# A change to a kernel

A Trainium2 kernel in raw Bass. Each change is traced through the code before it is run; then its result is given, and at the end why.

## The inputs

From the reference program:

~~~python
kernel_name = 'mk_decoder_postln_d2_seqx_r8_01f5c1'
~~~

The reference program's inputs, by name, type and shape:

~~~text
x: float32 [32, 128, 128]
ctx_1024: float32 [32, 128, 128]
L0_attn_Wq: float32 [24, 128]
L0_attn_Wk: float32 [24, 128]
L0_attn_Wv: float32 [128, 128]
L0_attn_Wo: float32 [128, 128]
L0_attn_scale: float32 []
L0_xattn_ln_gamma: float32 [128]
L0_xattn_ln_beta: float32 [128]
L0_xattn_w_q: float32 [128, 1024]
L0_xattn_w_kv: float32 [128, 2048]
L0_xattn_w_out: float32 [1024, 128]
L0_xattn_b_out: float32 [128]
L0_xattn_gate: float32 [1]
L0_ffn_router_w: float32 [128, 8]
L0_ffn_gate_proj: float32 [8, 128, 352]
L0_ffn_up_proj: float32 [8, 128, 352]
L0_ffn_down_proj: float32 [8, 352, 128]
L1_attn_W_in: float32 [400, 128]
L1_attn_conv_w: float32 [384, 4]
L1_attn_conv_b: float32 [384]
L1_attn_A_param: float32 [16]
L1_attn_dt_bias: float32 [16]
L1_attn_W_out: float32 [128, 128]
L1_xattn_Wq_c: float32 [128, 128]
L1_xattn_bq_c: float32 [128]
L1_xattn_Wk_s: float32 [128, 128]
L1_xattn_bk_s: float32 [128]
L1_xattn_Wv_s: float32 [128, 128]
L1_xattn_bv_s: float32 [128]
L1_xattn_Wq_s: float32 [128, 128]
L1_xattn_bq_s: float32 [128]
L1_xattn_Wk_c: float32 [128, 128]
L1_xattn_bk_c: float32 [128]
L1_xattn_Wv_c: float32 [128, 128]
L1_xattn_bv_c: float32 [128]
L1_xattn_Wg: float32 [128, 256]
L1_xattn_bg: float32 [128]
L1_ffn_Wr: float32 [128, 8]
L1_ffn_br: float32 [8]
L1_ffn_W1: float32 [8, 128, 512]
L1_ffn_b1: float32 [8, 512]
L1_ffn_W2: float32 [8, 512, 128]
L1_ffn_b2: float32 [8, 128]
~~~

## The kernel

This version passes the check below. Parts that the changes do not touch are left out, as marked.

~~~python
from contextlib import ExitStack
import numpy as np
import concourse.bass as bass
from concourse import mybir
F32 = mybir.dt.float32
F32R = mybir.dt.float32r
BF16 = mybir.dt.bfloat16
I32 = mybir.dt.int32
U32 = mybir.dt.uint32
ALU = mybir.AluOpType
ACT = mybir.ActivationFunctionType
AX = mybir.AxisListType
NB = 32
HB = 16
NT = 39
EPS = 1e-5
NEG = -1e38
WE = 1152
WF = 1030
# ... lines 20 to 63 left out
class Prog:
# ... lines 65 to 68 left out
    def add(self, eng, fn, wait, inc, step=1):
        waits = []
        for t in wait:
            if t is not None and self.seen.get((eng, t[0]), 0) < t[1]:
                self.seen[(eng, t[0])] = t[1]
                waits.append(t)
        if inc is not None:
            inc = (inc.split(".")[0] if step == 1 else inc) + "." + eng
        if inc is not None and inc not in self.sems:
            self.sems[inc] = self.ctx.enter_context(self.nc.semaphore(inc.replace(".", "_")))
            self.count[inc] = 0
        self.q[eng].append((waits, fn, inc, step))
        if inc is None:
            return None
        self.count[inc] += step
        return (inc, self.count[inc])
    def play(self, eng, e):
        for waits, fn, inc, step in self.q[eng]:
            for n, v in waits:
                e.wait_ge(self.sems[n], v)
            ins = fn(e)
            if inc is not None:
                ins.then_inc(self.sems[inc], step)
def build(nc, a, out, stop="F"):
    with ExitStack() as ctx:
        P = Prog(nc, ctx)
        def mm(o, lhsT, rhs, start=True, stop=True, wait=(), inc=None):
            return P.add("pe", lambda e: e.matmul(o, lhsT, rhs, start=start, stop=stop,
                                                  skip_group_check=True), wait, inc)
        def tp(o, i, wait=(), inc=None):
            return P.add("pe", lambda e: e.transpose(o, i, ident), wait, inc)
        def tt(o, x, y, op, wait=(), inc=None, eng="dve"):
            return P.add(eng, lambda e: e.tensor_tensor(o, x, y, op), wait, inc)
        def ts(o, x, s1, s2, op0, op1=None, wait=(), inc=None, eng="dve"):
            if op1 is None:
                return P.add(eng, lambda e: e.tensor_scalar(o, x, s1, None, op0), wait, inc)
            return P.add(eng, lambda e: e.tensor_scalar(o, x, s1, s2, op0, op1), wait, inc)
        def stt(o, x, s, y, op0, op1, wait=(), inc=None):
            return P.add("dve", lambda e: e.scalar_tensor_tensor(out=o, in0=x, scalar=s, in1=y, op0=op0, op1=op1),
                         wait, inc)
        def red(o, x, op, wait=(), inc=None, neg=False):
            return P.add("dve", lambda e: e.tensor_reduce(o, x, AX.X, op, negate=neg), wait, inc)
        def scan(o, x, y, wait=(), inc=None):
            return P.add("dve", lambda e: e.tensor_tensor_scan(o, x, y, 0.0, ALU.mult, ALU.add), wait, inc)
        def cp(o, x, wait=(), inc=None, eng="dve"):
            if eng == "act":
                return P.add("act", lambda e: e.activation(o, x, ACT.Copy), wait, inc)
            return P.add(eng, lambda e: e.tensor_copy(o, x), wait, inc)
        def rcp(o, x, wait=(), inc=None):
            return P.add("dve", lambda e: e.reciprocal(o, x), wait, inc)
        def act(o, x, f, wait=(), inc=None, bias=0.0, scale=1.0, accum=None):
            if accum is None:
                return P.add("act", lambda e: e.activation(o, x, f, bias=bias, scale=scale), wait, inc)
            return P.add("act", lambda e: e.activation(o, x, f, bias=bias, scale=scale, accum_out=accum), wait, inc)
        def fill(o, v, wait=(), inc=None, eng="dve"):
            return P.add(eng, lambda e: e.memset(o, v), wait, inc)
        def dma(o, x, wait=(), inc=None, eng="sp"):
            return P.add(eng, lambda e: e.dma_start(o, x), wait, inc, 16)
        top = [nc.sbuf_base + (-nc.sbuf_base) % 64]
        def at(name, cols, dt=F32, off=None):
            size = cols * (2 if dt == BF16 else 4)
            size += -size % 64
            if off is None:
                off = top[0]
                top[0] += size
            return nc.alloc_sbuf_tensor_at(name, [128, cols], dt, offset=off)
# ... lines 135 to 138 left out
        X = at("X", NB * 128)[:, :].rearrange("p (b c) -> p b c", b=NB)
        r0 = top[0]
# ... lines 141 to 150 left out
        r1 = region(8 * WE)
# ... lines 152 to 154 left out
        XR = [at(f"XR{i}", 512, F32R, off=r1 + 4096 + 2048 * i)[:, :].rearrange("p (k n) -> p k n", k=2) for i in range(2)]
        CR = [at(f"CR{i}", 512, F32R, off=r1 + 8192 + 2048 * i)[:, :].rearrange("p (k n) -> p k n", k=2) for i in range(2)]
        WCt = at("WCt", 8 * WE, off=r1)[:, :]
# ... lines 158 to 162 left out
        WFt = at("WFt", 8 * WF, off=r2)[:, :]
        r3 = region(2048 + 1024 + 1024)
        AL = at("AL", 2048, F32R, off=r3)[:, :].rearrange("p (h c) -> p h c", h=16)
        WVB = at("WVB", 1024, off=r3 + 8192)[:, :]
        WVL = at("WVL", 1024, F32R, off=r3 + 8192)[:, :]
        WOB = at("WOB", 1024, off=r3 + 12288)[:, :].rearrange("p (k c) -> p k c", k=8)
        r4 = region(256 * 3 + 256 + 2 * 1024 + 4 * 256)
        WQA = at("WQA", 256, off=r4)[:, :].rearrange("p (t c) -> p t c", t=2)
        WKA = at("WKA", 256, off=r4 + 1024)[:, :].rearrange("p (t c) -> p t c", t=2)
        WVA = at("WVA", 256, off=r4 + 2048)[:, :]
        AHI = at("AHI", 2048, F32R, off=r4 + 8192)[:, :].rearrange("p (h c) -> p h c", h=16)
        WOA = at("WOA", 256, off=r4 + 3072)[:, :].rearrange("p (t c) -> p t c", t=2)
        QA = [at(f"QA{i}", 1024, F32R, off=r2 + 16384 + 4096 * i)[:, :].rearrange("p (t n) -> p t n", t=2) for i in range(2)]
        VA = [at(f"VA{i}", 256, off=r2 + 24576 + 1024 * i)[:, :] for i in range(4)]
        PP = [at(f"PP{i}", 512)[:, :].rearrange("p (j s) -> p j s", j=4) for i in range(4)]
        PP += [at(f"PP{i}", 512, off=r2 + 28672 + 2048 * (i - 4))[:, :].rearrange("p (j s) -> p j s", j=4) for i in (4, 5)]
        depth = {"A": 6, "B": 4, "E": 4}
        PT = [at(f"PT{i}", 512)[:, :].rearrange("p (j s) -> p j s", j=4) for i in range(3)]
        o_ot = top[0]
        OT = [at(f"OT{i}", 1024)[:, :] for i in range(2)]
        SM = at("SM", 24)[:, :].rearrange("p (k j) -> p k j", k=6)
        MX = at("MX", 24)[:, :].rearrange("p (k j) -> p k j", k=6)
        RS = at("RS", 24)[:, :].rearrange("p (k j) -> p k j", k=6)
        ST = [at(f"ST{i}", 8)[:, :] for i in range(12)]
        MV = [at(f"MV{i}", 4)[:, :] for i in range(12)]
        XH = [at(f"XH{i}", 128)[:, :] for i in range(4)]
        SW = at("SW", 16)[:, :]
        o_bt = top[0]
        BT = at("BT", 128)[:, :]
        BTZ = at("BTZ", 128)[:, :]
        RTE = at("RTE", 360)[:, :]
        PS = [ctx.enter_context(nc.psum_tensor(f"bank{i}", [128, 512], F32)) for i in range(8)]
        bank = [t[:, :] for t in PS]
        rel = {}
        def last(key):
            return rel.get(key, [])
        WQR = at("WQR", 128, off=r3 + 12288)[:, :]
        t_kon0 = dma(KON[0:128, 0:C_N0], a["kon"][:, 0:C_N0], inc="ld.kon0", eng="act")
        t_par = dma(PAR[:, 0:S_N], a["par"], inc="ld.par")
        t_wqr = dma(WQR[0:24, :], a["wqr"], inc="ld.wqr")
        t_wk = dma(WKA, a["wk"], inc="ld.wk")
        t_kon1 = dma(KON[:, C_N0:C_N1], a["kon"][:, C_N0:C_N1], inc="ld.kon1", eng="act")
        t_wv = dma(WVA, a["wv"], inc="ld.wv", eng="act")
        t_xt, t_x = [], []
        for c in range(8):
            t_xt.append(dma(XT[:, 512 * c:512 * c + 512], a["xT"][:, 512 * c:512 * c + 512], inc=f"ld.xt{c}"))
            if c == 0:
                t_wo = dma(WOA, a["wo"], inc="ld.wo")
                t_bo = dma(BT, a["bo"], inc="ld.bo")
            t_x.append(dma(X[:, 4 * c:4 * c + 4, :], a["x"][:, 4 * c:4 * c + 4, :], inc=f"ld.x{c}"))
# ... lines 213 to 216 left out
        t_mf = stt(MF[0:24, :], KON[0:24, C_E:C_E + 256], PAR[0:24, S_SCALE:S_SCALE + 1],
                   KON[0:24, C_DD:C_DD + 256], ALU.mult, ALU.add, wait=[t_par, t_kon0], inc="A.mf")
        t = mm(bank[7][:, 0:256], WQR[0:24, :], MF[0:24, :], wait=[t_mf, t_wqr], inc="A.wq")
        t_wq = cp(WQA, bank[7][:, 0:256].rearrange("p (t c) -> p t c", t=2), wait=[t], inc="A.wqc")
        rel["Y"] = [t_wq]
        t_mfr = t
        cp(identb, ident, wait=[t_kon1], inc="k.bf")
# ... lines 224 to 227 left out
        def ln_stats(z, wait):
            k = nln[0] % 12
            nln[0] += 1
            t = P.add("dve", lambda e: e.bn_stats(ST[k][:, 0:6], z), list(wait) + last(("ln", k)), "ln.st")
            t = P.add("dve", lambda e: e.bn_aggr(MV[k][:, 0:2], ST[k][:, 0:6]), [t], "ln.ag")
            t = ts(MV[k][:, 2:3], MV[k][:, 1:2], EPS, None, ALU.add, wait=[t], inc="ln.ep")
            t = tt(MV[k][:, 3:4], MV[k][:, 2:3], SW[:, 0:1], ALU.pow, wait=[t, t_sw], inc="ln.pw", eng="pool")
            return k, t
        def ln_apply(o, z, st, wait, inc):
            k, t = st
            t = ts(o, z, MV[k][:, 0:1], MV[k][:, 3:4], ALU.subtract, ALU.mult, wait=list(wait) + [t], inc=inc)
# ... lines 239 to 393 left out
        tB = {}
# ... lines 395 to 432 left out
        NU = 2 * NB
# ... lines 434 to 443 left out
        for i in range(NA):
# ... lines 445 to 465 left out
            if i - 1 in sched:
                fn, c, t = sched[i - 1]
                (A_k2 if fn is A_k else A_q2)(c, t)
            if i in sched:
                fn, c, t = sched[i]
# ... lines 471 to 563 left out
        POS = [at(f"POS{h}", 32, I32, off=r4 + 5120 + 128 * h)[:, :].rearrange("p (k b) -> p k b", k=2)
               for h in range(2)]
        WR = [at(f"WR{h}", 32, off=r4 + 5376 + 128 * h)[:, :].rearrange("p (k b) -> p k b", k=2) for h in range(2)]
        TE = [at(f"TE{h}", 40, I32, off=r4 + 5632 + 192 * h)[:, :] for h in range(2)]
# ... lines 568 to 570 left out
        XS = [at(f"XS{k}", 128, off=r4 + 11264 + 512 * k)[:, :] for k in range(4)]
        YS = [at(f"YS{k}", 128, off=r4 + 13312 + 512 * k)[:, :] for k in range(4)]
        XST = [at(f"XST{k}", 128, off=r4 + 15360 + 512 * k)[:, :] for k in range(2)]
        NTI = at("NTI", 8, I32)[:, :]
        xs = [nc.dram_tensor(f"xs{h}", [NT * 128, 128], F32, kind="Internal").ap() for h in range(2)]
        ys = [nc.dram_tensor(f"ys{h}", [NT * 128, 128], F32, kind="Internal").ap() for h in range(2)]
# ... lines 577 to 579 left out
        tC = {}
        def route(h):
# ... lines 582 to 592 left out
            g = tt(t1, s, wide(m1), ALU.subtract, wait=[g], inc=n)
# ... lines 594 to 598 left out
            for oh, m, v in ((oh1, mp, mv), (oh2, m2, mv2)):
                src = p if oh is oh1 else t1
                if oh is oh2:
                    g = stt(RW[3], RW[1], -2.0, RW[0], ALU.mult, ALU.add, wait=[g], inc=n)
# ... lines 603 to 605 left out
                g = tt(t2, src, wide(m), ALU.is_equal, wait=[g], inc=n)
                yield
                g = tt(t2, t2, e8, ALU.mult, wait=[g], inc=n)
# ... lines 609 to 611 left out
                g = tt(oh, t2, wide(v), ALU.is_equal, wait=[g], inc=n)
                yield
            g = tt(MB, RW[1], RW[2], ALU.add, wait=[g], inc=n)
# ... lines 615 to 620 left out
            g = cp(excl, bank[m][:, 0:128], wait=[g, k], inc=n)
            g = cp(eb(cnt), bank[m][:, 128:256].rearrange("p (b e) -> p e b", e=8), wait=[g], inc=n)
            rel[("M", m)] = [g]
            yield
            g = tt(den, mp, m2, ALU.add, wait=[g], inc=n)
            g = rcp(RV[:, 6, :], den, wait=[g], inc=n)
            yield
            g = tt(WR[h][:, 0, :], mp, RV[:, 6, :], ALU.mult, wait=[g], inc=n)
            g = tt(WR[h][:, 1, :], m2, RV[:, 6, :], ALU.mult, wait=[g], inc=n)
# ... lines 630 to 632 left out
            g = tt(off, incl, cnt, ALU.subtract, wait=[g], inc=n)
            yield
            nt, tend, tst = (RV[:, k, 0:8] for k in (7, 8, 9))
            g = ts(NTI, eb(incl)[:, :, HB - 1], 127.0, None, ALU.add, wait=[g], inc=n)
            yield
            g = ts(NTI, NTI, 7, None, ALU.logical_shift_right, wait=[g], inc=n)
            g = cp(nt, NTI, wait=[g], inc=n)
            yield
            g = scan(tend, KON[:, C_ONE:C_ONE + 8], nt, wait=[g], inc=n)
            g = tt(tst, tend, nt, ALU.subtract, wait=[g], inc=n)
            yield
            g = ts(tst, tst, 128.0, None, ALU.mult, wait=[g], inc=n)
            g = tt(eb(off), eb(off), tst.unsqueeze(2).broadcast_to((128, 8, HB)), ALU.add, wait=[g], inc=n)
            yield
            g = tt(v3(excl), v3(excl), off.rearrange("p (e b) -> p b e", b=HB), ALU.add, wait=[g], inc=n)
            yield
            for k, oh in enumerate((oh1, oh2)):
                g = tt(t1, oh, v3(excl), ALU.mult, wait=[g], inc=n)
                yield
                g = red(RV[:, 10, :], t1, ALU.add, wait=[g], inc=n)
                g = cp(POS[h][:, k, :], RV[:, 10, :], wait=[g], inc=n)
                yield
            tC["pos", h] = g
            te = RTE[0:1, 0:NT * 8].rearrange("p (j e) -> p j e", e=8)
            g = tt(te, KON[0:1, C_J:C_J + NT].unsqueeze(2).broadcast_to((1, NT, 8)),
                   tend[0:1, :].unsqueeze(1).broadcast_to((1, NT, 8)), ALU.is_ge, wait=[g], inc=n)
            yield
            g = red(RTE[0:1, 320:320 + NT], te, ALU.add, wait=[g], inc=n)
            yield
            g = ts(TE[h][0:1, 0:NT], RTE[0:1, 320:320 + NT], 7.0, None, ALU.min, wait=[g], inc=n)
            tC["te", h] = g
            rel["route"] = [g]
            yield
        def scatter(h):
            for b in range(HB * h, HB * h + HB):
                for k in range(2):
                    idx = POS[h][:, k, b - HB * h:b - HB * h + 1]
                    tC["sc", h] = P.add("pool", lambda e, idx=idx, b=b: e.indirect_dma_start(
# ... lines 671 to 684 stand in the diff
                B_S(i)
            if 1 <= i <= NU:
                B_norm(i - 1)
            if i < NU:
                if i % 8 == 0 and i // 8 + 1 < NB // 2:
                    todo = jobs(i // 8 + 1)
                if i % 8 == 4 and i // 8 + 2 < NB // 2:
                    B_parts(i // 8 + 2)
                if i == NU - 8:
                    t_wc.append(dma(WCt[:, 0:3072], a["we"][:, 0:3072],
                                    wait=[r for k in range(2) for n in ("XR", "CR") for r in last((n, k))], inc="ld.wc1"))
                n = 2 if i % 2 == 0 else 1
                for _ in range(n):
                    if todo:
                        todo.pop(0)()
            if 2 <= i < NU + 2:
                B_T(i - 2)
            if 3 <= i < NU + 3:
                B_AV(i - 3)
            for fn, lag in ((B_route, 11), (B_tp, 10), (B_ln, 8), (B_out, 7)):
                j = i - lag
                if j >= 0 and j % 4 == 0 and j // 4 < NB:
                    fn(j // 4)
# ... lines 708 to 796 stand in the diff
                idx = POS[h][:, n, b - HB * h:b - HB * h + 1]
                g = P.add("pool", lambda e, idx=idx, n=n: e.indirect_dma_start(
                    GA[k][:, n, :], None, ys[h], bass.IndirectOffsetOnAxis(ap=idx, axis=0)),
                    [tC["ys", h, q] for q in range(4)] + last(("GA", k)), f"C.ga{k}", 16)
            return g
        def combine(b, g):
            h, k = b // HB, b % 4
            g = stt(X[:, b, :], GA[k][:, 0, :], WR[h][:, 0, b % HB:b % HB + 1], X[:, b, :], ALU.mult, ALU.add,
                    wait=[g], inc="C.z")
            g = stt(X[:, b, :], GA[k][:, 1, :], WR[h][:, 1, b % HB:b % HB + 1], X[:, b, :], ALU.mult, ALU.add,
                    wait=[g], inc="C.z")
            rel[("GA", k)] = [g]
            return ln_stats(X[:, b, :], [g])
        bg = steps([lambda: route(1), lambda: scatter(1)])
        CU = at("CU", 2048, off=r0)[:, :].rearrange("p (h l) -> p h l", h=16)
        XP = at("XP", 3 * 132, off=r0 + 8192)[:, :].rearrange("p (k s) -> p k s", k=3)
        CO = at("CO", 384, off=r0 + 9792)[:, :].rearrange("p (k s) -> p k s", k=3)
        XTK = at("XTK", 128, off=r0 + 11328)[:, :]
        CUT = at("CUT", 16, off=r0 + 11840)[:, :]
        WDT = at("WDT", 1024, off=r0 + 12288)[:, :].rearrange("p (b c) -> p b c", b=8)
        CM = at("CM", 2048, off=r2 + 33024)[:, :].rearrange("p (h l) -> p h l", h=16)
        X3T = [at(f"X3T{k}", 128, off=r2 + 41216 + 512 * k)[:, :] for k in range(4)]
        WIN = at("WIN", 384, off=r2 + 43264)[:, :].rearrange("p (k c) -> p k c", k=3)
        WOD = at("WOD", 128, off=r2 + 44800)[:, :]
        EL = PP[0:3]
        Y0 = at("Y0", 128, off=r2 + 47360)[:, :]
        Y0T = at("Y0T", 128, off=r2 + 47872)[:, :]
        RN = [at(f"RN{g}", 128, off=o_ot + 6144 + 512 * g)[:, :] for g in range(4)]
        DW = [at(f"DW{k}", 128, off=o_bt if k == 3 else None)[:, :] for k in range(4)]
        DO = [at(f"DO{k}", 256, off=r3 + 14336 + 1024 * k)[:, :].rearrange("p (j s) -> p j s", j=2) for k in range(2)]
        WX = at("WX", 1024, off=r4)[:, :].rearrange("p (k c) -> p k c", k=8)
        SEL = KON[:, C_SEL:C_SEL + 1024].rearrange("p (b c) -> p b c", b=8)
        ones = KON[:, C_ONE:C_ONE + 128]
        t_win = dma(WIN, a["win"], wait=b_end + [tB["av_pe"]], inc="ld.win", eng="act")
# ... lines 831 to 837 stand in the diff
        def D_tp(b):
            m = m_bank()
            g = tp(bank[m][:, 0:128], X[:, b, :], wait=[tC["x3", b]] + last(("M", m)), inc="D.xt")
            g = cp(X3T[b % 4], bank[m][:, 0:128], wait=[g, tB["av_pe"]] + last(("X3T", b % 4)), inc="D.xtc", eng="act")
            rel[("M", m)] = [g]
            tD["x3t", b] = g
        def D_dt(b):
            g = mm(bank[0][:, 0:128], WDT[:, b % 8, :], X3T[b % 4], start=(b % 8 == 0), stop=(b % 8 == 7),
                   wait=[tD["x3t", b], t_wdt] + (last("DT") if b % 8 == 0 else []), inc="D.dt")
            rel[("X3T", b % 4)] = [g]
            tD["dt", b] = g
        def D_conv():
            m = m_bank()
            for k in range(3):
                g = mm(bank[m][:, 128 * k:128 * k + 128], WIN[:, k, :], X3T[0],
                       wait=([tD["x3t", 0], t_win] + last(("M", m))) if k == 0 else (), inc="D.in" if k == 2 else None)
            rel[("X3T", 0)] = [g]
            g = cp(XP[:, :, 3:131], bank[m][:, 0:384].rearrange("p (k s) -> p k s", k=3), wait=[g, t_xp], inc="S")
            rel[("M", m)] = [g]
            tD["conv"] = g
        def ssd():
            g = tD["conv"]
            for k in range(3):
                w = S_CW + 4 * k
                g = ts(CO[:, k, :], XP[:, k, 0:128], PAR[:, w:w + 1], PAR[:, S_CB + k:S_CB + k + 1], ALU.mult, ALU.add,
                       wait=[g, t_xp], inc="S")
                for i in range(1, 4):
                    g = stt(CO[:, k, :], XP[:, k, i:i + 128], PAR[:, w + i:w + i + 1], CO[:, k, :], ALU.mult, ALU.add,
                            wait=[g], inc="S")
                if k == 0:
                    c = tt(CM, CO[:, 0, :].unsqueeze(1).broadcast_to((128, 16, 128)),
                           KON[:, C_HM:C_HM + 16].unsqueeze(2).broadcast_to((128, 16, 128)), ALU.mult,
                           wait=[g, tB["av_pe"]], inc="S", eng="pool")
# ... lines 871 to 873 left out
            k = tp(bank[m][:, 0:128], CO[:, 2, :], wait=[g] + last(("M", m)), inc="S")
            k = cp(XTK, bank[m][:, 0:128], wait=[k], inc="S")
# ... lines 876 to 880 left out
            u = tt(CU[0:16, :, :], DW[2][0:16, :].unsqueeze(1).broadcast_to((16, 16, 128)),
                   KON[0:16, C_I16:C_I16 + 16].unsqueeze(2).broadcast_to((16, 16, 128)), ALU.mult,
                   wait=[tD["cum", 0], t_kon, t_cu] + b_end, inc="S")
# ... lines 884 to 886 left out
            q = ts(CUT, bank[m][:, 0:16], -1.0, None, ALU.mult, wait=[q], inc="S")
# ... lines 888 to 891 left out
            for n in range(6):
                if 2 <= n:
                    hg = n - 2
                    m = m_bank()
                    for j in range(4):
                        h = 4 * hg + j
                        y = mm(bank[m][:, 8 * j:8 * j + 8], EL[hg % 3][:, j, :], XTK[:, 8 * h:8 * h + 8],
                               wait=([w[hg], k] + last(("M", m))) if j == 0 else (), inc="S")
                    rel[("PP", hg % 3)] = [y]
                    y = cp(Y0[:, 32 * hg:32 * hg + 32], bank[m][:, 0:32], wait=[y, tB["av_pe"]], inc="S")
                    rel[("M", m)] = [y]
                if 1 <= n < 5:
                    hg = n - 1
                    m = m_bank()
                    x = mm(bank[m], CO[:, 1, :], CM[:, 4 * hg:4 * hg + 4, :], wait=[c, g] + last(("M", m)), inc="S")
                    w[hg] = tt(EL[hg % 3], EL[hg % 3], bank[m].rearrange("p (j l) -> p j l", j=4), ALU.mult,
                               wait=[x, d[hg]], inc="S")
                    rel[("M", m)] = [w[hg]]
                if n < 4:
                    m = m_bank()
                    mm(bank[m], identb, masksb, start=True, stop=False, wait=[t_bf2] + last(("M", m)))
                    x = mm(bank[m], ones, CU[:, 4 * n:4 * n + 4, :], start=False, stop=True, wait=[u], inc="S")
# ... lines 914 to 925 left out
        def dgroup(g):
# ... lines 927 to 939 left out
            x = act(DW[0], DW[2], ACT.Exp, scale=-1.0, wait=[x], inc=n)
            yield
            rel["DW2"] = [x]
            x = scan(DW[3], ones, DW[0], wait=[x, tA["xb", NB - 1]], inc=n)
            yield
            x = tt(DW[1], DW[1], DW[3], ALU.mult, wait=[x, y], inc=n)
            x = rcp(RN[g], DW[1], wait=[x, tB["y_pe"]], inc=n)
# ... lines 947 to 949 left out
        def front(bs):
            st = {}
            n = len(bs)
            for i in range(n + 8):
# ... lines 954 to 962 left out
                if 7 <= i < n + 7:
# ... lines 964 to 968 left out
                    if b % 8 == 7:
                        tD["dtb", b // 8] = ts(RN[b // 8], bank[0][:, 0:128], PAR[:, S_DTB:S_DTB + 1], None, ALU.add,
                                               wait=[tD["dt", b], tB["y_pe"]], inc="D.n")
# ... lines 972 to 978 left out
        def D_expand(v):
            m = m_bank()
            for j in range(2):
                b = 2 * v + j
                g = mm(bank[m][:, 128 * j:128 * j + 128], SEL[:, b % 8, :], RN[b // 8],
                       wait=([tD["rn", b // 8]] + last(("M", m))) if j == 0 else (), inc="D.e" if j else None)
            g = tt(DO[v % 2], bank[m][:, 0:256].rearrange("p (j s) -> p j s", j=2),
                   Y0T.unsqueeze(1).broadcast_to((128, 2, 128)), ALU.mult,
                   wait=[g, tD["y0"], tB["y_pe"]] + last(("DO", v % 2)), inc="D.o")
            rel[("M", m)] = [g]
            tD["o", v] = g
        def D_out(v):
            m = m_bank()
            for j in range(2):
                g = mm(bank[m][:, 128 * j:128 * j + 128], DO[v % 2][:, j, :], WOD,
                       wait=([tD["o", v], t_wod] + last(("M", m))) if j == 0 else (), inc="D.y" if j else None)
            rel[("DO", v % 2)] = [g]
            x = X[:, 2 * v:2 * v + 2, :]
            g = tt(x, bank[m][:, 0:256].rearrange("p (j s) -> p j s", j=2), x, ALU.add,
                   wait=[g] + [tC["x3", 2 * v + j] for j in range(2)] + [tD["x3t", 2 * v + j] for j in range(2)],
                   inc="D.z")
            rel[("M", m)] = [g]
            for j in range(2):
                tD["ln", 2 * v + j] = ln_stats(X[:, 2 * v + j, :], [g])
        def D_ln(v):
            for b in (2 * v, 2 * v + 1):
                tD["x4", b] = ln_apply(X[:, b, :], X[:, b, :], tD["ln", b], [], "D.x4")
        def D_x4t(v):
            m = m_bank()
            for j in range(2):
                g = tp(bank[m][:, 128 * j:128 * j + 128], X[:, 2 * v + j, :],
                       wait=([tD["x4", 2 * v], tD["x4", 2 * v + 1]] + last(("M", m))) if j == 0 else (),
                       inc="D.x4t" if j else None)
            g = cp(XT[:, 256 * v:256 * v + 256], bank[m][:, 0:256],
                   wait=[g, tD["y0"], tD["rn", 3] if v >= 12 else None], inc="D.x4c", eng="act")
            rel[("M", m)] = [g]
            tD["x4t", v] = g
# ... lines 1016 to 1023 stand in the diff
                tD["wx"] = dma(WX, a["wx"], wait=[tC["te", 1]] + last("route"), inc="ld.wx", eng="act")
            elif i >= NT + 5:
                next(fr, None)
                from_queue()
                if ("y0" in tD and ("rn", 1) in tD) or D_next[0]:
                    for fn, n in ((D_x4t, 3), (D_out, 1), (D_ln, 2), (D_expand, 0)):
                        if 0 <= D_next[0] - n < NB // 4:
# ... lines 1031 to 1037 stand in the diff
            return
        EQ = [at(f"EQ{k}", 1024, off=r1 + 4096 * k)[:, :].rearrange("p (k n) -> p k n", k=4) for k in range(3)]
        EV = [at(f"EV{k}", 512, off=r1 + 12288 + 2048 * k)[:, :].rearrange("p (j c) -> p j c", j=4) for k in range(3)]
        WSF = [at(f"WSF{k}", WF, off=r1 + 18432 + 4160 * k)[:, :] for k in range(3)]
        EC = [at(f"EC{k}", 512, off=r3 + 2048 * k)[:, :].rearrange("p (d n) -> p d n", d=2) for k in range(2)]
        EX = [at(f"EX{k}", 256, off=r3 + 4096 + 1024 * k)[:, :] for k in range(2)]
        ED = [at(f"ED{k}", 256, off=r3 + 6144 + 1024 * k)[:, :] for k in range(2)]
        EZ = [at(f"EZ{k}", 256, off=r3 + 8192 + 1024 * k)[:, :] for k in range(2)]
        HT = [at(f"HT{k}", 512, off=r3 + 10240 + 2048 * k)[:, :].rearrange("p (k n) -> p k n", k=4) for k in range(2)]
        X5T = [at(f"X5T{k}", 128, off=r1 + 30912 + 512 * k)[:, :] for k in range(8)]
        FZ = [at(f"FZ{k}", 128, off=r4 + 11264 + 512 * k)[:, :] for k in range(2)]
        FS = at("FS", 64, off=r4 + 12288)[:, :].rearrange("p (k e) -> p k e", k=8)
        FI = at("FI", 64, U32, off=r4 + 12544)[:, :].rearrange("p (k e) -> p k e", k=8)
        MS = at("MS", 16, off=r4 + 12800)[:, :]
        c_end = [tC["ac", 2 * NT - 1], tC["d_pe"], tC["y_act"]] + [tC["ys", 1, q] for q in range(4)]
        SCL = float(1.0 / np.sqrt(np.float32(128.0)))
        t_nbg = ts(PAR[:, S_N + 1:S_N + 2], PAR[:, S_BG:S_BG + 1], 0.5, None, ALU.mult, wait=[t_par], inc="E.nbg")
        tE = {}
        def par(k):
            return PAR[:, k:k + 1]
        def E_qk(v):
            x4 = XT[:, 256 * v:256 * v + 256]
            cx = CT[:, 256 * v:256 * v + 256]
            r = v % 3
            xw = [tD["x4t", v], tD["wx"]]
            m = m_bank()
            mm(bank[m][:, 0:256], WX[:, 0, :], x4, wait=xw + last(("M", m)))
            g = mm(bank[m][:, 256:512], WX[:, 3, :], cx, inc="E.q")
            g0 = ts(EQ[r][:, 0, :], bank[m][:, 0:256], par(S_BQC), SCL, ALU.add, ALU.mult,
                    wait=[g] + last(("EQ", r)) + c_end, inc="E.qc")
            tE["q", v] = ts(EQ[r][:, 1, :], bank[m][:, 256:512], par(S_BQS), SCL, ALU.add, ALU.mult, inc="E.qc")
# ... lines 1069 to 1075 left out
        def E_v(v):
# ... lines 1077 to 1084 left out
            tE["v", v] = cp(EV[r], bank[m].rearrange("p (j c) -> p j c", j=4), wait=[g] + last(("EV", r)) + c_end,
# ... lines 1086 to 1102 left out
        def E_T(v):
            g = sm_tp("E", v, bank[3], tE["n", v], last("ET"))
            g = cp(PT[v % 3], bank[3].rearrange("p (j s) -> p j s", j=4), wait=[g] + last(("PT", v % 3)), inc="E.pt",
# ... lines 1106 to 1121 left out
        def E_gate(v):
# ... lines 1123 to 1127 left out
            g = act(EX[v % 2], bank[m][:, 0:256], ACT.Tanh, bias=PAR[:, S_N + 1:S_N + 2], scale=0.5,
                    wait=[g, t_nbg] + last(("EX", v % 2)) + c_end, inc="E.ex")
            rel[("M", m)] = [g]
            tE["ex", v] = g
        def E_mix(v):
            g = stt(ED[v % 2], EX[v % 2], 1.0, ED[v % 2], ALU.add, ALU.mult, wait=[tE["ex", v], tE["d", v]], inc="E.m")
            rel[("EX", v % 2)] = [g]
            g = stt(ED[v % 2], ED[v % 2], 0.5, EC[v % 2][:, 1, :], ALU.mult, ALU.add, wait=[g], inc="E.m")
            rel[("EC", v % 2)] = [g, tE["g", v]]
            g = tt(EZ[v % 2], ED[v % 2], XT[:, 256 * v:256 * v + 256], ALU.add, wait=[g] + last(("EZ", v % 2)) + c_end,
# ... lines 1138 to 1140 left out
        def E_tp(v):
# ... lines 1142 to 1146 left out
            g = cp(X[:, 2 * v:2 * v + 2, :], bank[m][:, 0:256].rearrange("p (j s) -> p j s", j=2),
                   wait=[g, tD["x4t", v]], inc="E.zc", eng="act")
# ... lines 1149 to 1156 left out
        tF = {}
        def F_top(v):
            m = m_bank()
            for j in range(2):
                g = tp(bank[m][:, 128 * j:128 * j + 128], X[:, 2 * v + j, :],
                       wait=([tE["x5", v]] + last(("M", m))) if j == 0 else (), inc="F.xt" if j else None)
            tF["xt", v] = g
            for j in range(2):
                b = 2 * v + j
                g = act(X5T[b % 8], bank[m][:, 128 * j:128 * j + 128], ACT.Copy, accum=MS[:, b % 16:b % 16 + 1],
                        wait=[tF["xt", v]] + last(("X5T", b % 8)) + last(("MS", b % 16)) + c_end, inc="F.x")
                tF["x", b] = g
            rel[("M", m)] = [g]
        def F_score(v):
            m = m_bank()
            for j in range(2):
                b = 2 * v + j
                g = mm(bank[m][0:1, 8 * j:8 * j + 8], MS[:, b % 16:b % 16 + 1], PAR[:, S_WR1:S_WR1 + 8],
                       wait=[tF["x", b]] + (last(("M", m)) if j == 0 else []), inc="F.s")
                rel[("MS", b % 16)] = [g]
            for j in range(2):
                b = 2 * v + j
                k = b % 4
                s = FS[0:1, k, :]
                q = stt(s, bank[m][0:1, 8 * j:8 * j + 8], 1.0 / 128, PAR[0:1, S_BR:S_BR + 8], ALU.mult, ALU.add,
                        wait=[g] + c_end, inc="F.t")
                if j == 1:
                    rel[("M", m)] = [q]
                q = P.add("dve", lambda e, k=k: e.max(FS[0:1, 4 + k, :], FS[0:1, k, :]), [q], "F.t")
                q = P.add("dve", lambda e, k=k: e.max_index(FI[0:1, k, :], FS[0:1, 4 + k, :], FS[0:1, k, :]),
                          [q], "F.t")
                tF["i", b] = q
        def F_w(b):
            tF["w", b] = staged(WSF[b % 3], WFt, WF, FI[0:1, b % 4, 0:1], [tF["i", b], t_wf] + last(("WSF", b % 3))
                                + c_end, "F.w")
        def F_h(b):
            w, k = WSF[b % 3], b % 2
            for f in range(4):
                g = mm(bank[7][:, 128 * f:128 * f + 128], w[:, 128 * f:128 * f + 128], X5T[b % 8],
                       wait=([tF["w", b], tF["x", b]] + last("FH")) if f == 0 else (), inc="F.h" if f == 3 else None)
            for f in range(4):
                q = act(HT[k][:, f, :], bank[7][:, 128 * f:128 * f + 128], ACT.Relu, bias=w[:, 1024 + f:1025 + f],
                        wait=([g] + last(("HT", k)) + c_end) if f == 0 else (), inc="F.r" if f == 3 else None)
            rel["FH"] = [q]
            tF["h", b] = q
        def F_out(b):
            w, k = WSF[b % 3], b % 2
            m = m_bank()
            for f in range(4):
                g = mm(bank[m][:, 0:128], w[:, 512 + 128 * f:640 + 128 * f], HT[k][:, f, :], start=(f == 0),
                       stop=(f == 3), wait=([tF["h", b]] + last(("M", m))) if f == 0 else (),
                       inc="F.o" if f == 3 else None)
            rel[("HT", k)] = [g]
            g = stt(FZ[k], bank[m][:, 0:128], w[:, 1028:1029], X5T[b % 8], ALU.add, ALU.add,
                    wait=[g] + last(("FZ", k)) + c_end, inc="F.z")
            rel[("M", m)] = [g]
            rel[("WSF", b % 3)] = [g]
            rel[("X5T", b % 8)] = [g]
            tF["z", b] = g
        def F_tp(b):
            m = m_bank()
            g = tp(bank[m][:, 0:128], FZ[b % 2], wait=[tF["z", b]] + last(("M", m)), inc="F.zt")
            rel[("FZ", b % 2)] = [g]
            g = cp(X[:, b, :], bank[m][:, 0:128], wait=[g, tF["xt", b // 2]], inc="F.zc", eng="act")
            rel[("M", m)] = [g]
            tF["zc", b] = g
        def F_st(b):
            tF["ln", b] = ln_stats(X[:, b, :], [tF["zc", b]])
        def F_ln(b):
            g = ln_apply(X[:, b, :], X[:, b, :], tF["ln", b], [], "F.y")
            tF["st"] = dma(out[b], X[:, b, :], wait=[g], inc="st")
# ... lines 1228 to 1257 left out
def finish(P, nc, dma, X, out, toks, done=None):
    if done is None:
        done = [dma(out.rearrange("b t c -> t b c"), X, wait=toks, inc="st")]
    P.add("sp", lambda e: e.nop(), done, None)
    with nc.Block() as blk:
        @blk.sync
        def _(e):
            P.play("sp", e)
        @blk.scalar
        def _(e):
            P.play("act", e)
        @blk.vector
        def _(e):
            P.play("dve", e)
        @blk.gpsimd
        def _(e):
            P.play("pool", e)
        @blk.tensor
        def _(e):
            P.play("pe", e)
def layouts(i):
# ... lines 1279 to 1308 left out
    win = i["L1_attn_W_in"]
    wdt = np.zeros((128, 8, 8, 16), f)
    for b in range(8):
        wdt[:, b, b, :] = win[384:400].T
    wf = np.zeros((128, 8, WF), f)
# ... lines 1314 to 1318 left out
    wx = np.stack([i["L1_xattn_" + n].T for n in ("Wq_c", "Wk_s", "Wv_s", "Wq_s", "Wk_c", "Wv_c")]
# ... lines 1320 to 1346 left out
~~~

## The check

Each version is built for the chip and then run in the instruction-level simulator with its race detector on. The run must end, and the outputs must be finite and agree with the reference within bounds. A version can fail by a data race, a semaphore race, a deadlock, NaN or inf, wrong values, a read of memory that it has not written, or a refusal by the build. The simulator fills memory that was never written with NaN and refuses most reads of bytes that still belong to an earlier tile.

## Change 1, to the kernel above

~~~diff
--- before.py
+++ after.py
@@ -671,14 +671,96 @@
                         xs[h], bass.IndirectOffsetOnAxis(ap=idx, axis=0), X[:, b, :], None),
                         [tC["pos", h], tB["x2", b], t_xz[h]], f"C.sc{h}", 16)
                     yield
-        NU = 4 * NB
-        todo = []
         def steps(gens):
             for g in gens:
                 yield from g()
+        WS = [at(f"WS{k}", WE, off=r3 + 4608 * k)[:, :] for k in range(3)]
+        HS = [at(f"HS{k}", 384, off=o_ot + 1536 * k)[:, :] for k in range(2)]
+        AC = [at(f"AC{k}", 384, off=o_ot + 3072 + 1536 * k)[:, :] for k in range(2)]
+        HS0 = [at(f"HSB{k}", 384, off=r0 + 1536 * k)[:, :] for k in range(2)]
+        AC0 = [at(f"ACB{k}", 384, off=r0 + 3072 + 1536 * k)[:, :] for k in range(2)]
+        def q_end():
+            return [r for k in range(2) for n in ("XR", "CR") for r in last((n, k))]
+        regs = {}
+        def staged(o, w, width, idx, wait, inc):
+            def fn(e):
+                if "r" not in regs:
+                    regs["r"] = e.alloc_register("expert")
+                e.reg_load(regs["r"], idx)
+                v = e.snap(regs["r"], min_val=0, max_val=7)
+                return e.tensor_copy(o, w[:, bass.ds(v * width, width)])
+            return P.add("dve", fn, wait, inc)
+        def C_load(t):
+            h, j, k = t // NT, t % NT, t % 4
+            tC["xs", t] = dma(XS[k], xs[h][128 * j:128 * j + 128, :],
+                                 wait=[tC["sc", h]] + q_end() + last(("XS", k)), inc=f"C.xs{k}")
+        def C_T(t):
+            bk = 1 + t % 2
+            g = tp(bank[bk][:, 384:512], XS[t % 4], wait=[tC["xs", t]] + last(("GU", bk)), inc="C.t")
+            rel[("XS", t % 4)] = [g]
+            g = cp(XST[t % 2], bank[bk][:, 384:512], wait=[g] + last(("XST", t % 2)), inc="C.tc", eng="act")
+            rel[("GU", bk)] = [g]
+            tC["xt", t] = g
+        def C_W(t):
+            h, j = t // NT, t % NT
+            tC["ws", t] = staged(WS[t % 3], WCt, WE, TE[h][0:1, j:j + 1],
+                                 [tC["te", h]] + t_wc + last(("WS", t % 3)) + q_end()
+                                 + ([tB["ot", NB - 1], tB["y_pe"]] if t >= 2 else []), "C.ws")
+        def C_GU(t):
+            hs, ac = (HS0[t % 2], AC0[t % 2]) if t < 4 else (HS[t % 2], AC[t % 2])
+            for u in range(2):
+                bk = 1 + 2 * u + t % 2
+                for f in range(3):
+                    g = mm(bank[bk][:, 128 * f:128 * f + 128], WS[t % 3][:, 384 * u + 128 * f:384 * u + 128 * f + 128],
+                           XST[t % 2], wait=([tC["xt", t], tC["ws", t]] + last(("GU", bk))) if f == 0 else (),
+                           inc="C.gu" if f == 2 else None)
+                if u == 0:
+                    s = act(hs, bank[bk][:, 0:384], ACT.Silu, wait=[g] + last(("HS", t % 2)), inc="C.si")
+                    rel[("GU", bk)] = [s]
+            rel[("XST", t % 2)] = [g]
+            g = tt(ac, hs, bank[3 + t % 2][:, 0:384], ALU.mult, wait=[s, g] + last(("AC", t % 2)),
+                   inc="C.ac")
+            rel[("GU", 3 + t % 2)] = [g]
+            rel[("HS", t % 2)] = [g]
+            tC["ac", t] = g
+        def C_D(t):
+            h, j = t // NT, t % NT
+            ac = AC0[t % 2] if t < 4 else AC[t % 2]
+            for f in range(3):
+                g = mm(bank[7][:, 0:128], ac[:, 128 * f:128 * f + 128],
+                       WS[t % 3][:, 768 + 128 * f:768 + 128 * f + 128], start=(f == 0), stop=(f == 2),
+                       wait=([tC["ac", t]] + last("CY")) if f == 0 else (), inc="C.d" if f == 2 else None)
+            rel[("WS", t % 3)] = [g]
+            rel[("AC", t % 2)] = [g]
+            tC["d_pe"] = g
+            k = t % 4
+            g = cp(YS[k], bank[7][:, 0:128], wait=[g] + last(("YS", k)), inc="C.yc", eng="act")
+            rel["CY"] = [g]
+            tC["y_act"] = g
+            g = dma(ys[h][128 * j:128 * j + 128, :], YS[k], wait=[g], inc=f"C.ys{k}", eng="act")
+            rel[("YS", k)] = [g]
+            tC["ys", h, k] = g
+        def experts():
+            n = 2 * NT
+            for i in range(n + 5):
+                if i < n:
+                    C_load(i)
+                if i >= 5:
+                    C_D(i - 5)
+                if 2 <= i < n + 2:
+                    C_W(i - 2)
+                if 3 <= i < n + 3:
+                    C_GU(i - 3)
+                if 2 <= i < n + 2:
+                    C_T(i - 2)
+                yield i
+        NU = 4 * NB
+        todo = []
         t_wc = [dma(WCt[:, 3072:8 * WE], a["we"][:, 3072:8 * WE], wait=a_pe, inc="ld.wc0")]
+        ex = experts()
+        EB = 8
         bg = steps([lambda: route(0), lambda: scatter(0)])
-        for i in range(NU + 15):
+        for i in range(NU + EB):
             if i < 13:
                 A_tail(NA + i)
             if i < NU:
@@ -708,89 +790,17 @@
             if i > 4 * HB + 8:
                 next(bg, None)
                 next(bg, None)
+            if i == NU + 2:
+                rel["DT"] = last(("S", 0))
+                for k, key in ((1, ("S", 1)), (2, ("T", 0)), (3, ("T", 1)), (4, "O")):
+                    rel[("GU", k)] = last(key)
+            if i == NU + 4:
+                rel["CY"] = last("Y")
+            if NU <= i < NU + EB:
+                next(ex)
         for _ in bg:
             pass
-        if stop == "B":
-            finish(P, nc, dma, X, out, [tB["x2", b] for b in range(NB)])
-            return
-        WS = [at(f"WS{k}", WE, off=r3 + 4608 * k)[:, :] for k in range(3)]
-        HS = [at(f"HS{k}", 384, off=o_ot + 1536 * k)[:, :] for k in range(2)]
-        AC = [at(f"AC{k}", 384, off=o_ot + 3072 + 1536 * k)[:, :] for k in range(2)]
-        q_end = [r for k in range(2) for n in ("XR", "CR") for r in last((n, k))]
         b_end = [tB["r", NB - 1], tB["ot", NB - 1], tB["y_pe"]]
-        regs = {}
-        def staged(o, w, width, idx, wait, inc):
-            def fn(e):
-                if "r" not in regs:
-                    regs["r"] = e.alloc_register("expert")
-                e.reg_load(regs["r"], idx)
-                v = e.snap(regs["r"], min_val=0, max_val=7)
-                return e.tensor_copy(o, w[:, bass.ds(v * width, width)])
-            return P.add("dve", fn, wait, inc)
-        def C_load(t):
-            h, j, k = t // NT, t % NT, t % 4
-            tC["xs", t] = dma(XS[k], xs[h][128 * j:128 * j + 128, :],
-                                 wait=[tC["sc", h]] + q_end + last(("XS", k)), inc=f"C.xs{k}")
-        def C_T(t):
-            bk = 1 + t % 2
-            g = tp(bank[bk][:, 384:512], XS[t % 4], wait=[tC["xs", t]] + last(("GU", bk)), inc="C.t")
-            rel[("XS", t % 4)] = [g]
-            g = cp(XST[t % 2], bank[bk][:, 384:512], wait=[g] + last(("XST", t % 2)), inc="C.tc", eng="act")
-            rel[("GU", bk)] = [g]
-            tC["xt", t] = g
-        def C_W(t):
-            h, j = t // NT, t % NT
-            tC["ws", t] = staged(WS[t % 3], WCt, WE, TE[h][0:1, j:j + 1],
-                                 [tC["te", h]] + t_wc + last(("WS", t % 3)) + b_end, "C.ws")
-        def C_GU(t):
-            for u in range(2):
-                bk = 1 + 2 * u + t % 2
-                for f in range(3):
-                    g = mm(bank[bk][:, 128 * f:128 * f + 128], WS[t % 3][:, 384 * u + 128 * f:384 * u + 128 * f + 128],
-                           XST[t % 2], wait=([tC["xt", t], tC["ws", t]] + last(("GU", bk))) if f == 0 else (),
-                           inc="C.gu" if f == 2 else None)
-                if u == 0:
-                    s = act(HS[t % 2], bank[bk][:, 0:384], ACT.Silu, wait=[g] + last(("HS", t % 2)), inc="C.si")
-                    rel[("GU", bk)] = [s]
-            rel[("XST", t % 2)] = [g]
-            g = tt(AC[t % 2], HS[t % 2], bank[3 + t % 2][:, 0:384], ALU.mult, wait=[s, g] + last(("AC", t % 2)),
-                   inc="C.ac")
-            rel[("GU", 3 + t % 2)] = [g]
-            rel[("HS", t % 2)] = [g]
-            tC["ac", t] = g
-        def C_D(t):
-            h, j = t // NT, t % NT
-            for f in range(3):
-                g = mm(bank[7][:, 0:128], AC[t % 2][:, 128 * f:128 * f + 128],
-                       WS[t % 3][:, 768 + 128 * f:768 + 128 * f + 128], start=(f == 0), stop=(f == 2),
-                       wait=([tC["ac", t]] + last("CY")) if f == 0 else (), inc="C.d" if f == 2 else None)
-            rel[("WS", t % 3)] = [g]
-            rel[("AC", t % 2)] = [g]
-            tC["d_pe"] = g
-            k = t % 4
-            g = cp(YS[k], bank[7][:, 0:128], wait=[g] + last(("YS", k)), inc="C.yc", eng="act")
-            rel["CY"] = [g]
-            tC["y_act"] = g
-            g = dma(ys[h][128 * j:128 * j + 128, :], YS[k], wait=[g], inc=f"C.ys{k}", eng="act")
-            rel[("YS", k)] = [g]
-            tC["ys", h, k] = g
-        rel["DT"], rel["CY"] = last(("S", 0)), last("Y")
-        for k, key in ((1, ("S", 1)), (2, ("T", 0)), (3, ("T", 1)), (4, "O")):
-            rel[("GU", k)] = last(key)
-        def experts(beside):
-            n = 2 * NT
-            for i in range(n + 5):
-                if i < n:
-                    C_load(i)
-                if i >= 5:
-                    C_D(i - 5)
-                if 2 <= i < n + 2:
-                    C_W(i - 2)
-                if 3 <= i < n + 3:
-                    C_GU(i - 3)
-                if 2 <= i < n + 2:
-                    C_T(i - 2)
-                beside(i)
         def gather(b):
             h, k = b // HB, b % 4
             for n in range(2):
@@ -831,7 +841,7 @@
         t_wdt = dma(WDT, a["wdt"], wait=b_end, inc="ld.wdt", eng="act")
         t_wod = dma(WOD, a["wod"], wait=b_end + [tB["av_pe"]], inc="ld.wod", eng="act")
         t_wf = dma(WFt, a["wf"], wait=b_end + [tB["av_pe"]], inc="ld.wf", eng="act")
-        t_cu = fill(CU, 0.0, wait=b_end, inc="D.xp", eng="pool")
+        t_cu = fill(CU, 0.0, wait=b_end + [tC["d_pe"]], inc="D.xp", eng="pool")
         t_xp = fill(XP, 0.0, wait=b_end, inc="D.xp", eng="pool")
         tD = {}
         queue, squeue = [], []
@@ -1016,8 +1026,8 @@
         fr = front(range(HB))
         def beside(i):
             if i < NT - 1:
-                next(bg, None)
-                next(bg, None)
+                for _ in range(3):
+                    next(bg, None)
             elif i == NT - 1:
                 for _ in bg:
                     pass
@@ -1031,7 +1041,8 @@
                             fn(D_next[0] - n)
                     D_next[0] += 1
         D_next = [0]
-        experts(beside)
+        for i in ex:
+            beside(i)
         assert D_next[0] >= NB // 4 + 3, D_next
         if stop == "C":
             finish(P, nc, dma, X, out, [tC["x3", b] for b in range(HB)] + [t_wod, t_wf, tD["wx"]])
~~~

### Trace

1. The diff, hunk by hunk.
   - Hunk 1 moves `WS`, `HS`, `AC`, `staged` and the `C_*` helpers ahead of the attention loop.
     - It adds `HS0` at `r0 + 1536*k` and `AC0` at `r0 + 3072 + 1536*k`, used for t < 4.
     - `q_end` becomes a function. `C_W` waits for `q_end()`, plus `ot` and `y_pe` from t = 2.
     - `experts` becomes a generator, and the loop shrinks from `NU + 15` to `NU + EB`, with EB = 8.
   - Hunk 2 hands banks 0 to 4 and 7 over at `i == NU + 2` and `NU + 4`, and calls `next(ex)` for i = NU to NU+7. It removes the stop "B" exit.
   - Hunk 3 adds `tC["d_pe"]` to the wait of `t_cu`, the Pool fill of `CU` at `r0`.
   - Hunk 4 changes two background steps per trip to three.
   - Hunk 5 replaces `experts(beside)` with `for i in ex: beside(i)`.

2. Does the shorter loop drop attention work? NU = 4*32 = 128, so i runs from 0 to 135.
   - The longest lag is `(B_route, 11)`. Its last unit is j = 124, at i = 135, which is reached.
   - `B_tp(31)` falls at 134, `B_ln(31)` at 132, `B_out(31)` at 131, `B_AV(127)` at 130 and `B_T(127)` at 129. Nothing is lost.

3. Is `tC["sc", 0]` present and final at `C_load(0)`, i = 128?
   - `bg` gets two steps per trip from i = 73, so 110 steps by the end of i = 127.
   - `scatter(0)` yields 32 times. The printed yields of `route`, with its loops run out, number about thirty, and the omitted lines add a few more. The sum is well below 110.
   - The `for h` background of half 1 starts only after the loop, once `B_route(31)` has been emitted.

4. Body n of the generator runs at i = 128 + n.
   - n = 0, 1: `C_load(0)`, `C_load(1)`.
   - n = 2 (i = 130): `C_load(2)`, `C_W(0)`, `C_T(0)`.
   - n = 3 (i = 131): `C_GU(0)`, among others.
   - n = 4 (i = 132): `C_W(2)`.
   - n = 5 (i = 133): `C_D(0)`.
   - n = 6 (i = 134): `C_D(1)`, `C_W(4)`, `C_GU(3)`, `C_T(4)`.
   - n = 7 (i = 135): `C_D(2)`, `C_W(5)`, `C_GU(4)`, `C_T(5)`.
   - `C_D(3)` belongs to n = 8, which is emitted only by the later `for i in ex`.

5. Does `WS` overwrite live weights?
   - `WS[0]` and `WS[1]` cover r3+0 to 9216: all of `AL` and the first 1024 bytes of `WVL`. The wait is `q_end()`, the last releases of `XR` and `CR`. The last `jobs(15)` is queued at i = 112 and popped over the following trips, so those keys should be settled by 128. The job bodies are left out.
   - `WS[2]` covers r3+9216 to 13824, touching `WOB` at 12288. `C_W(2)` waits for `y_pe`, and `B_out(31)` was emitted one trip earlier, so the token can be the final one. The body that sets it is left out.

6. Are the banks handed over late enough? At i = 130 the last score, transpose and AV units have been emitted before `rel[("GU", k)] = last(key)`, and `C_T(0)` follows in the same trip. Bank 7 goes over at i = 132, after `B_out(31)` at 131, and its first expert use is `C_D(0)` at 133. The releases are set in omitted lines, but the trip numbers are consistent.

7. `HS` and `AC` at `o_ot` from t = 4.
   - They alias `OT`. The Silu of t = 4 waits for the `C.gu` increment of a matmul placed after `B_out(31)` on TensorE.
   - The Trainium skill (TensorE page) states that matmuls start and end in program order, so reads of `OT` by earlier matmuls are over. This closes as far as the readers are on TensorE.

8. `HS0` and `AC0` at `r0` from i = 131.
   - What `r0` holds is declared in lines 141 to 150, which are left out. TensorE readers traced earlier are covered by the same in-order completion. For other readers no finding can be drawn.

9. Next, the later owners of `r0`. `CU` is 2048 fp32 columns at `r0`, bytes 0 to 8192. `HS0` covers 0 to 3072. `AC0[0]` covers 3072 to 4608 and `AC0[1]` covers 4608 to 6144. All four lie inside `CU`. `XP` at 8192 and `WDT` at 12288 lie clear of them.

10. The guard is `t_cu = fill(CU, 0.0, wait=b_end + [tC["d_pe"]], inc="D.xp", eng="pool")`. Which `C_D` does the token name?
    - It is read after the loop, once bodies 0 to 7 are emitted. `C_D` has run for t = 0, 1, 2, so the token is `C.d.pe` at 3.
    - t = 3 satisfies `t < 4`, so `C_GU(3)` writes `AC0[1]`, and `C_D(3)` reads it with `ac = AC0[t % 2] if t < 4`. That read would raise the counter to 4, a value the fill does not await.

11. Could another wait order the two?
    - Fill behind read: the terms of `b_end` and the token were all created before body 8, and so was everything on the Pool queue ahead of the fill. None can depend on `C_D(3)`.
    - Read behind fill: `C_D(3)` waits for `tC["ac", 3]` (DVE, body 6) and `last("CY")` (ACT copy of t = 2). Neither comes from the fill. The TensorE instructions before it, `C_GU(4)` and `C_T(5)`, were emitted before the fill too. The printed lines put no TensorE instruction waiting on `t_cu` between them; `t_cu` is first named by the write of `u` in `ssd`, far later.
    - So a Pool write and TensorE reads of r0+4608 to 6144 are unordered.

12. Is the clash also likely in time? After `C_D(2)`, TensorE must run the six matmuls of `C_GU(4)`, which need the staged `WS[1]`, and then `C_T(5)`, before `C_D(3)`. Pool may start as soon as `C_D(2)` and `b_end` are done. Zeros may well reach `AC0[1]` before it is read, so row tile 3 of half 0 could also come out wrong.

13. Does `AC0[0]` share the fault? Its last use is t = 2, covered by the token at 3. `HS0[1]` is read by the DVE multiply of t = 3 in body 6; whether `tB["r", 31]` covers it depends on omitted lines. It is at most a second instance of the same fault.

14. The remaining hunks.
    - Body 8 is the first in the final loop, so `beside(i)` begins at 8. Trips 8 to 37 give 90 background steps at three each, and i = 38 drains the rest, so `tC["te", 1]` exists before `C_W(39)`.
    - `D_next` starts only from NT + 5 = 44, unaffected by the missing trips 0 to 7.
    - The dynamic copy in `staged` is unchanged. No new operand is illegal for its engine, and the new tiles alias existing space.

15. Weighing: the loop bounds, banks and weight slots hold as printed. The fault that stands on every schedule is the `CU` fill ordered only after `C_D(2)`, while `C_D(3)` still reads `AC0[1]` beneath it. Wrong values would be a consequence, but the race detector should report the unordered pair first. The forecast is a data race.

Verdict before the run: it fails with a data race (chance of passing: 4 in 100).

### Result

The version failed with a data race.

~~~text
RaceCondition: Single-core race (core 0)
READ(ACB1_185) without proper synchronization with prior op WRITE(CU_186) which is Pool instruction #395, but this READ is only synchronized with Pool instructions through #394.
Prior Instruction I-10747 :  PL Memset wait:S[C_pe]>=16 out=[dt.float32@CU_186_set:[[2048, 128], [1, 2048]]] mode=Const constant=0  update:S[D_pool]++1
Current Instruction I-16219 :  PE Matmult wait:S[C_act]>=12 out=[dt.float32@bank7_set:[[512, 128], [1, 128]]] in=[dt.float32@WS0_175_set+768:[[1152, 128], [1, 128]], dt.float32@ACB1_185_set:[[384, 128], [1, 128]]] start_tensor_calc=True stop_tensor_calc=False tile_size=(128, 128) tile_position=(0, 0) 
~~~

## Trying a fix

Steps 10 and 11 found this fault. `ACB1` is `AC0[1]`. The prior instruction's `C_pe>=16` counts five `C_T`, eight `C_GU` and three `C_D` increments, ending at `C_D(2)`. The current matmul, with `C_act>=12`, is `C_D(3)`. Tile 3 can leave `r0`.

~~~diff
--- before.py
+++ after.py
@@ -708,5 +708,5 @@
                                  + ([tB["ot", NB - 1], tB["y_pe"]] if t >= 2 else []), "C.ws")
         def C_GU(t):
-            hs, ac = (HS0[t % 2], AC0[t % 2]) if t < 4 else (HS[t % 2], AC[t % 2])
+            hs, ac = (HS0[t % 2], AC0[t % 2]) if t < 3 else (HS[t % 2], AC[t % 2])
             for u in range(2):
                 bk = 1 + 2 * u + t % 2
@@ -726,5 +726,5 @@
         def C_D(t):
             h, j = t // NT, t % NT
-            ac = AC0[t % 2] if t < 4 else AC[t % 2]
+            ac = AC0[t % 2] if t < 3 else AC[t % 2]
             for f in range(3):
                 g = mm(bank[7][:, 0:128], ac[:, 128 * f:128 * f + 128],
~~~

The last user of `r0` becomes tile 2, and `C_D(2)`, which the fill awaits, follows its Silu and multiply. Tile 3 now writes over `OT` one trip earlier, at i = 134, but `C_W(3)` follows the DVE waits for `ot` and `y_pe`, and `B_out(31)` was emitted at 131. No space is added. The main risk is another clash that the first message hid, perhaps with left-out lines. Chance of passing: 84 in 100.

The patched version passed the check.

The run confirms that the `CU` fill no longer meets a read or write of the expert tiles at `r0`; the patched version was not run on a chip. The patch is a cure: `C_D(2)` is now the last reader of `AC0`, and the fill already awaits it. Only tile 3's use of the spare buffers is given up, so its Silu and multiply write over `OT` instead. The early start of the experts stays. That nothing still uses `OT` when tile 3 writes there rests partly on left-out lines; the check found no fault there.

## Why change 1 failed

A wait orders an instruction behind the increments that its count includes, and behind what those increments follow; it does not order it behind a later increment. That engines are otherwise unordered comes from the Trainium skill's architecture page. `tC["d_pe"]` is a Python value, read when `t_cu` is emitted, so it cannot stand for a `C_D` emitted later.

Before the change the experts kept `HS` and `AC` at `o_ot` for every tile, so none of their tiles lay under `CU`, and `b_end` was enough for the fill.

A chip can be harmed: Pool may zero `AC0[1]` before TensorE reads it. That is not run.

The trace in hindsight. The forecast was right. Steps 10 and 11 decided it: the token names `C_D(2)`, and nothing orders `C_D(3)` with the fill.

Step 10 is false in its numbers: "the token is `C.d.pe` at 3" and "raise the counter to 4". `inc.split(".")[0]` makes one semaphore `C.pe`; the values are 16 and 20. The conclusion holds, since 16 is still short of `C_D(3)`. Step 13 repeats the wrong number in "the token at 3". Step 3 is false where it says that the printed yields of `route` number about thirty: with the loops run out they are 19. Its conclusion holds, since 19 and 32 plus the few left-out lines stay below 110.

Steps 3, 5, 6, 7, 8 and 13 rested partly on left-out lines. The patched version passed with the same early schedule, so the check found no fault there. Step 13's possible `HS0[1]` overlap is closed by the patch: tile 1 is now the last to use that buffer, and its multiply precedes `C_D(1)`.

To carry over. When a loop becomes a generator consumed in two parts, and code between the parts waits on a "latest" token such as `tC["d_pe"]`, work out which iteration that token names and compare it with the last iteration that uses the aliased buffer.
